# A change to a kernel

A Trainium2 kernel in Tile for eight cores. Each change is traced through the code before it is run; then its result is given, and at the end why.

## The inputs

From the reference program:

~~~python
kernel_name = 'mk_seq_postln_d1_jaxref_r4_88f30e'
~~~

The reference program's inputs, by name, type and shape, before any split over the cores:

~~~text
L0_attn_x: bfloat16 [16, 512, 256]
L0_attn_qkv_w: bfloat16 [768, 256]
L0_attn_proj_w: bfloat16 [256, 256]
L0_attn_proj_b: bfloat16 [256]
L0_attn_slopes: bfloat16 [16]
L0_ffn_routing_W: bfloat16 [8, 256]
L0_ffn_expert_bias: bfloat16 [8]
L0_ffn_sW1: bfloat16 [256, 128]
L0_ffn_sb1: bfloat16 [128]
L0_ffn_sW2: bfloat16 [128, 256]
L0_ffn_sb2: bfloat16 [256]
L0_ffn_rW1: bfloat16 [8, 256, 128]
L0_ffn_rb1: bfloat16 [8, 128]
L0_ffn_rW2: bfloat16 [8, 128, 256]
L0_ffn_rb2: bfloat16 [8, 256]
~~~

## The kernel

This version passes the check below.

~~~python
import math
import ml_dtypes
import numpy as np
from concourse import bass, mybir
from concourse.bass import MemoryType
BF = mybir.dt.bfloat16
F32 = mybir.dt.float32
ACT = mybir.ActivationFunctionType
ALU = mybir.AluOpType
AX = mybir.AxisListType
EXP_SET = "natural_log_exp_and_others"
SILU_SET = "silu_and_others"
GROUPS = [(0, 6), (6, 5), (11, 5)]
GROUP_OF = [g for g, (_, n) in enumerate(GROUPS) for _ in range(n)]
KR = 96
KA = 101
def input_shard_spec():
    return {"L0_attn_x": (("core_a", "core_b", "hbm"), None, None)}
def _constants():
    bf = ml_dtypes.bfloat16
    ident = np.eye(128, dtype=np.float32)
    perm = np.zeros((128, 128), np.float32)
    for j in range(128):
        base, d = j // 16 * 16, j % 16
        perm[base + (d + 8) % 16, j] = 1.0
    inv = (1.0 / 10000.0 ** (np.arange(0, 16, 2, dtype=np.float32) / np.float32(16))).astype(np.float32)
    ang = (np.arange(512, dtype=np.float32)[:, None] * inv[None, :]).astype(np.float32)
    sin = np.tile(np.sin(ang), (1, 2)).T
    cos = np.tile(np.cos(ang), (1, 2)).T
    sgn = np.where(np.arange(16) < 8, -1.0, 1.0)[:, None]
    cost = np.tile(cos, (8, 1))
    sint = np.tile(sin * sgn, (8, 1))
    dist = np.minimum(np.arange(128)[:, None] - np.arange(128)[None, :], 0).astype(np.float32)
    c128 = np.concatenate([ident, perm, cost, sint, dist], axis=1).astype(bf)
    k = np.arange(512)
    krow = np.stack([k % 128, k // 128 * 128, np.ones(512), np.ones(512), np.ones(512)])
    krow = np.tile(krow[:, None, :], (1, 6, 1)).reshape(5, 6 * 512).astype(bf)
    qpos = np.tile(k[None, :].astype(np.float32), (16, 1))
    return np.ascontiguousarray(c128), np.ascontiguousarray(krow), np.ascontiguousarray(qpos)
def kernel(tc, ins, outs):
    nc = tc.nc
    x_in = ins["L0_attn_x"]
    out = outs[0]
    c128_np, krow_np, qpos_np = _constants()
    c128_d = nc.inline_tensor(c128_np, name="c128")
    krow_d = nc.inline_tensor(krow_np, name="krow")
    qpos_d = nc.inline_tensor(qpos_np, name="qpos")
    groups = [list(range(8))]
    with (
        tc.tile_pool(name="const", bufs=1) as cp,
        tc.tile_pool(name="big", bufs=1) as bp,
        tc.tile_pool(name="work", bufs=2) as wp,
        tc.tile_pool(name="dram", bufs=1, space=MemoryType.DRAM) as dp,
        tc.tile_pool(name="ppool", bufs=5) as pp,
        tc.tile_pool(name="ps", bufs=2, space=MemoryType.PSUM) as ps_s,
        tc.tile_pool(name="po", bufs=1, space=MemoryType.PSUM) as ps_o,
        tc.tile_pool(name="ph", bufs=2, space=MemoryType.PSUM) as ps_h,
        tc.tile_pool(name="py", bufs=1, space=MemoryType.PSUM) as ps_y,
        nc.allow_low_precision(reason="bf16 activations"),
        tc.manual_schedule(engines={mybir.EngineType.PE, mybir.EngineType.Activation}),
    ):
        c128 = cp.tile([128, 1408], BF, name="c128t")
        nc.sync.dma_start(out=c128[:], in_=c128_d[:, :])
        ident, perm = c128[:, 0:128], c128[:, 128:256]
        cs_tab = c128[:, 256:1280].rearrange("p (t n) -> p t n", t=2)
        dist = c128[:, 1280:1408]
        xs = bp.tile([128, 8, 256], BF, name="xs")
        xv = x_in[:, :, :].flatten_outer_dims().rearrange("(t p) c -> p t c", p=128)
        nc.scalar.dma_start(out=xs[:, 0:4, :], in_=xv[:, 0:4, :])
        wn = bp.tile([128, 6, 256], BF, name="wn")
        wv = ins["L0_attn_qkv_w"][:, :].rearrange("(t p) c -> p t c", p=128)
        nc.gpsimd.dma_start(out=wn[:, 0:4, :], in_=wv[:, 0:4, :])
        slb = cp.tile([128, 16], BF, name="slb")
        nc.sync.dma_start(out=slb[:], in_=ins["L0_attn_slopes"][:].unsqueeze(0).to_broadcast([128, 16]))
        sl16 = cp.tile([16, 1], BF, name="sl16")
        nc.sync.dma_start(out=sl16[:], in_=ins["L0_attn_slopes"][:].unsqueeze(1))
        qpos = cp.tile([16, 512], F32, name="qpost")
        nc.sync.dma_start(out=qpos[:], in_=qpos_d[:, :])
        kt = bp.tile([128, 2, 3, 512], BF, name="kt")
        nc.scalar.dma_start(out=kt[KR:KA, :, :, :], in_=krow_d[:, :].rearrange("r (b g n) -> r b g n", b=2, g=3))
        nc.scalar.dma_start(out=wn[:, 4:6, :], in_=wv[:, 4:6, :])
        nc.sync.dma_start(out=xs[:, 4:8, :], in_=xv[:, 4:8, :])
        pwn = bp.tile([128, 2, 256], BF, name="pwn")
        nc.sync.dma_start(out=pwn[:], in_=ins["L0_attn_proj_w"][:, :].rearrange("(t p) c -> p t c", p=128))
        pbb = bp.tile([128, 256], BF, name="pbb")
        nc.sync.dma_start(out=pbb[:], in_=ins["L0_attn_proj_b"][:].unsqueeze(0).to_broadcast([128, 256]))
        rwn = cp.tile([8, 256], BF, name="rwn")
        nc.sync.dma_start(out=rwn[:], in_=ins["L0_ffn_routing_W"][:, :])
        ebb = cp.tile([128, 8], BF, name="ebb")
        nc.sync.dma_start(out=ebb[:], in_=ins["L0_ffn_expert_bias"][:].unsqueeze(0).to_broadcast([128, 8]))
        w1 = bp.tile([128, 9, 2, 128], BF, name="w1")
        for e in range(8):
            nc.sync.dma_start(out=w1[:, e, :, :], in_=ins["L0_ffn_rW1"][e, :, :].rearrange("(t p) h -> p t h", p=128))
        nc.sync.dma_start(out=w1[:, 8, :, :], in_=ins["L0_ffn_sW1"][:, :].rearrange("(t p) h -> p t h", p=128))
        w2 = bp.tile([128, 9, 256], BF, name="w2")
        nc.sync.dma_start(out=w2[:, 0:8, :], in_=ins["L0_ffn_rW2"][:, :, :].rearrange("e h d -> h e d"))
        nc.sync.dma_start(out=w2[:, 8, :], in_=ins["L0_ffn_sW2"][:, :])
        b1n = cp.tile([9, 128], BF, name="b1n")
        nc.sync.dma_start(out=b1n[0:8, :], in_=ins["L0_ffn_rb1"][:, :])
        nc.sync.dma_start(out=b1n[8:9, :], in_=ins["L0_ffn_sb1"][:].unsqueeze(0))
        b2 = cp.tile([9, 256], BF, name="b2")
        nc.sync.dma_start(out=b2[0:8, :], in_=ins["L0_ffn_rb2"][:, :])
        nc.sync.dma_start(out=b2[8:9, :], in_=ins["L0_ffn_sb2"][:].unsqueeze(0))
        nc.scalar.preload_act_table_set(EXP_SET)
        qm = bp.tile([128, 16, 1024], BF, name="qm")
        for b in range(2):
            for h0 in range(0, 16, 4):
                nc.gpsimd.memset(qm[0:KR, h0 : h0 + 4, b * 512 : b * 512 + 512].bitcast(mybir.dt.uint32), 0)
        sl8 = cp.tile([128, 16], F32, name="sl8")
        nc.vector.tensor_scalar(sl8[:], slb[:], 8.0, None, op0=ALU.mult)
        c16 = cp.tile([16, 1], F32, name="c16")
        nc.vector.tensor_scalar(c16[:], sl16[:], 32.0, None, op0=ALU.mult)
        cq = cp.tile([16, 512], F32, name="cq")
        arow = cp.tile([16, 5, 512], BF, name="arow")
        nc.vector.tensor_scalar(cq[:], qpos[:], 0.0, c16[:], op0=ALU.mult, op1=ALU.add)
        nc.vector.tensor_copy(arow[:, 0, :], cq[:])
        nc.vector.tensor_copy(arow[:, 1, :], cq[:])
        nc.vector.tensor_scalar(cq[:], qpos[:], c16[:], -1.0, op0=ALU.mult, op1=ALU.mult)
        for i in range(2, 5):
            nc.vector.tensor_copy(arow[:, i, :], cq[:])
            if i < 4:
                nc.vector.tensor_sub(cq[:], cq[:], arow[:, i, :])
        arow_d = dp.tile([16, 5, 512], BF, name="arow_d")
        nc.sync.dma_start(out=arow_d[:], in_=arow[:])
        for b in range(2):
            nc.sync.dma_start(
                out=qm[KR:KA, :, b * 512 : b * 512 + 512], in_=arow_d[:].rearrange("h r n -> r h n")
            )
        edec = bp.tile([128, 16, 128], BF, name="edec")
        vt = bp.tile([128, 8, 16, 17], BF, name="vt")
        nc.vector.memset(vt[:, :, :, 16:17], 1.0)
        cT = bp.tile([9, 4, 256], BF, name="cT")
        nc.vector.memset(cT[:], 1.0)
        wT = bp.tile([128, 2, 1024], BF, name="wT")
        xT = bp.tile([128, 2, 2, 512], BF, name="xT")
        vpT = bp.tile([128, 2, 2, 256], BF, name="vpT")
        def xpose8(dst, srcs, engine):
            t = ps_s.tile([128, 1024], BF, name="s")
            for i, (src, idm) in enumerate(srcs):
                nc.tensor.transpose(t[:, i * 128 : (i + 1) * 128], src, idm)
            if engine == "act":
                nc.scalar.copy(dst, t[:].rearrange("p (a n) -> p a n", a=2))
            else:
                nc.vector.tensor_copy(dst, t[:].rearrange("p (a n) -> p a n", a=2))
        def cchunk(t, cc):
            return t[:, cc * 128 : (cc + 1) * 128]
        def w_pose(half, engine):
            srcs = []
            for cc in range(2):
                for t in (half, 2 + half):
                    for idm in (ident, perm):
                        srcs.append((cchunk(wn[:, t, :], cc), idm))
            xpose8(wT[:, :, half * 512 : half * 512 + 512], srcs, engine)
        def x_pose(b, engine):
            srcs = [(cchunk(xs[:, b * 4 + t, :], cc), ident) for cc in range(2) for t in range(4)]
            xpose8(xT[:, b, :, :], srcs, engine)
        def vp_pose(engine):
            srcs = []
            for w, base in ((wn, 4), (pwn, 0)):
                for cc in range(2):
                    for t in range(2):
                        srcs.append((cchunk(w[:, base + t, :], cc), ident))
            xpose8(vpT[:].rearrange("p a c n -> p a (c n)"), srcs, engine)
        x_pose(0, "act")
        w_pose(0, "dve")
        def rope(b, half, which, pool):
            tmp = wp.tile([128, 2, 512], BF, name="ropetmp")
            if pool == "s":
                t = ps_s.tile([128, 2, 512], F32, name="s")
                parts = [t[:, 0, :], t[:, 1, :]]
            else:
                parts = None
            for r in range(2):
                if parts is None:
                    dst = ps_h.tile([128, 512], F32, name="h")[:]
                else:
                    dst = parts[r]
                col = half * 512 + which * 256 + r * 128
                for cc in range(2):
                    nc.tensor.matmul(
                        dst, lhsT=wT[:, cc, col : col + 128], rhs=xT[:, b, cc, :], start=cc == 0, stop=cc == 1
                    )
                if parts is None:
                    nc.vector.tensor_mul(tmp[:, r, :], dst, cs_tab[:, r, :])
                    yield
            if parts is not None:
                nc.vector.tensor_mul(tmp[:], t[:], cs_tab)
            dense = wp.tile([128, 512], BF, name="dense", bufs=4)
            nc.vector.tensor_add(dense[:], tmp[:, 0, :], tmp[:, 1, :])
            h_lo, h_hi = half * 8, half * 8 + 8
            for g, (g0, n) in enumerate(GROUPS):
                a, z = max(g0, h_lo), min(g0 + n, h_hi)
                if a >= z:
                    continue
                if which == 1:
                    nc.sync.dma_start(
                        out=kt[(a - g0) * 16 : (z - g0) * 16, b, g, :], in_=dense[(a - h_lo) * 16 : (z - h_lo) * 16, :]
                    )
                else:
                    for h in range(a, z):
                        eng = nc.sync if h % 2 == 0 else nc.gpsimd
                        eng.dma_start(
                            out=qm[(h - g0) * 16 : (h - g0) * 16 + 16, h, b * 512 : b * 512 + 512],
                            in_=dense[(h - h_lo) * 16 : (h - h_lo) * 16 + 16, :],
                        )
            yield
        for b in range(2):
            for g, (g0, n) in enumerate(GROUPS):
                if n < 6:
                    nc.gpsimd.memset(kt[64:KR, b, g, :].bitcast(mybir.dt.uint32), 0)
        def vproj(b, pair):
            t = ps_h.tile([128, 2, 256], F32, name="h")
            for i in range(2):
                tok = pair * 2 + i
                for cc in range(2):
                    nc.tensor.matmul(
                        t[:, i, :],
                        lhsT=xT[:, b, cc, tok * 128 : tok * 128 + 128],
                        rhs=vpT[:, 0, cc, :],
                        start=cc == 0,
                        stop=cc == 1,
                    )
            nc.vector.tensor_copy(
                vt[:, b * 4 + pair * 2 : b * 4 + pair * 2 + 2, :, 0:16],
                t[:].rearrange("p t (h d) -> p t h d", h=16),
            )
            yield
        def run(gen):
            for _ in gen:
                pass
        run(rope(0, 0, 1, "s"))
        run(rope(0, 0, 0, "s"))
        w_pose(1, "act")
        vp_pose("act")
        run(rope(0, 1, 1, "s"))
        run(rope(0, 1, 0, "s"))
        for h in range(16):
            nc.scalar.activation(edec[:, h, :], dist, ACT.Exp, scale=sl8[:, h : h + 1])
        run(vproj(0, 0))
        run(vproj(0, 1))
        x_pose(1, "dve")
        xb = bp.tile([128, 8, 256], BF, name="xb")
        for t in range(8):
            nc.gpsimd.tensor_add(xb[:, t, :], xs[:, t, :], pbb[:])
        rwT = cp.tile([128, 2, 8], BF, name="rwT")
        b1T = cp.tile([128, 9], F32, name="b1T")
        def small_pose():
            t = ps_h.tile([128, 512], BF, name="h")
            for cc in range(2):
                nc.tensor.transpose(t[:, cc * 8 : cc * 8 + 8], cchunk(rwn[:], cc), ident[0:8, 0:8])
            nc.tensor.transpose(t[:, 16:25], b1n[:], ident[0:9, 0:9])
            nc.vector.tensor_copy(rwT[:], t[:, 0:16].rearrange("p (c e) -> p c e", c=2))
            nc.vector.tensor_copy(b1T[:], t[:, 16:25])
            yield
        units = [(b, j) for b in range(2) for j in (0, 2)]
        p_tiles = {}
        pv_tiles = {}
        o_tiles = {}
        def scores(n):
            u, h = divmod(n, 16)
            b, j0 = units[u]
            g = GROUP_OF[h]
            q0 = b * 512 + j0 * 128
            s = ps_s.tile([128, 4, 256], F32, name="s")
            for kb in range(4):
                def mm(rows, c0, c1):
                    nc.tensor.matmul(
                        s[:, kb, c0:c1],
                        lhsT=kt[0:rows, b, g, kb * 128 : kb * 128 + 128],
                        rhs=qm[0:rows, h, q0 + c0 : q0 + c1],
                        start=True,
                        stop=True,
                    )
                if kb < j0:
                    mm(KA, 0, 256)
                elif kb == j0:
                    mm(KR, 0, 128)
                    mm(KA, 128, 256)
                else:
                    mm(KR, 0, 256)
            p = pp.tile([128, 1280], BF, name="p")
            nc.scalar.activation(p[:, 0:1024], s[:].rearrange("p k q -> p (k q)"), ACT.Exp, scale=0.25)
            d = p[:, j0 * 256 : j0 * 256 + 768].rearrange("p (a n) -> p a n", a=2)[:, :, 0:128]
            nc.gpsimd.tensor_mul(d, d, edec[:, h, :].unsqueeze(1).to_broadcast([128, 2, 128]))
            p_tiles[n] = p
        def pv(n):
            u, h = divmod(n, 16)
            b, j0 = units[u]
            p = p_tiles.pop(n)
            hb, hi = divmod(h, 8)
            if hi == 0:
                pv_tiles[u] = ps_o.tile([128, 2, 8, 17], F32, name="o")
            o = pv_tiles[u]
            for jq in range(2):
                for kb in range(4):
                    nc.tensor.matmul(
                        o[:, jq, hi, :],
                        lhsT=p[:, kb * 256 + jq * 128 : kb * 256 + jq * 128 + 128],
                        rhs=vt[:, b * 4 + kb, h, :],
                        start=kb == 0,
                        stop=kb == 3,
                    )
            if hi == 7:
                if hb == 0:
                    o_tiles[u] = wp.tile([128, 2, 256], BF, name="osb")
                r = wp.tile([128, 2, 8], F32, name="rsum")
                nc.vector.reciprocal(r[:], o[:, :, :, 16])
                nc.vector.tensor_mul(
                    o_tiles[u][:, :, hb * 128 : hb * 128 + 128].rearrange("p j (h d) -> p j h d", h=8),
                    o[:, :, :, 0:16],
                    r[:].unsqueeze(3).to_broadcast([128, 2, 8, 16]),
                )
        st = {}
        eps = cp.tile([128, 1], F32, name="eps")
        nc.vector.memset(eps[:], 1e-5)
        def layernorm_stats(y, tag):
            mv = wp.tile([128, 2, 2], F32, name="mv" + tag)
            for t in range(2):
                stats = wp.tile([128, 6], F32, name="bst" + tag)
                nc.vector.bn_stats(stats[:], y[:, t, :])
                nc.vector.bn_aggr(mv[:, t, :], stats[:])
            return mv
        def layernorm_rstd(mv, tag):
            rstd = wp.tile([128, 2], F32, name="rstd" + tag)
            nc.scalar.activation(rstd[:], mv[:, :, 1], ACT.Ln, bias=eps[:])
            nc.scalar.activation(rstd[:], rstd[:], ACT.Exp, scale=-0.5)
            return rstd
        def layernorm_apply(dst, y, mv, rstd):
            for t in range(2):
                nc.vector.tensor_scalar(
                    dst[:, t, :], y[:, t, :], mv[:, t, 0:1], rstd[:, t : t + 1], op0=ALU.subtract, op1=ALU.mult
                )
        def post(u, tail=False):
            b, j0 = units[u]
            t0 = b * 4 + j0
            osb = o_tiles[u]
            ot = ps_h.tile([128, 2, 256], BF, name="h")
            for cc in range(2):
                for t in range(2):
                    nc.tensor.transpose(ot[:, cc, t * 128 : t * 128 + 128], cchunk(osb[:, t, :], cc), ident)
            osT = wp.tile([128, 2, 256], BF, name="osT")
            nc.vector.tensor_copy(osT[:], ot[:])
            yield
            y = ps_y.tile([128, 2, 256], F32, name="y")
            nc.tensor.matmul(y[:], lhsT=ident, rhs=xb[:, t0 : t0 + 2, :], start=True, stop=False)
            for t in range(2):
                for cc in range(2):
                    nc.tensor.matmul(
                        y[:, t, :],
                        lhsT=osT[:, cc, t * 128 : t * 128 + 128],
                        rhs=vpT[:, 1, cc, :],
                        start=False,
                        stop=t == 1 and cc == 1,
                    )
            mv = layernorm_stats(y, "a")
            yield
            rstd = layernorm_rstd(mv, "a")
            x1 = wp.tile([128, 2, 256], BF, name="x1")
            layernorm_apply(x1, y, mv, rstd)
            yield
            xt = ps_h.tile([128, 2, 256], BF, name="h")
            for cc in range(2):
                for t in range(2):
                    nc.tensor.transpose(xt[:, cc, t * 128 : t * 128 + 128], cchunk(x1[:, t, :], cc), ident)
            x1T = wp.tile([128, 2, 256], BF, name="x1T")
            nc.vector.tensor_copy(x1T[:], xt[:])
            yield
            lg_ps = ps_h.tile([128, 2, 8], F32, name="h")
            for t in range(2):
                for cc in range(2):
                    nc.tensor.matmul(
                        lg_ps[:, t, :],
                        lhsT=x1T[:, cc, t * 128 : t * 128 + 128],
                        rhs=rwT[:, cc, :],
                        start=cc == 0,
                        stop=cc == 1,
                    )
            lg = wp.tile([128, 2, 8], F32, name="lg")
            nc.vector.tensor_add(lg[:], lg_ps[:], ebb[:].unsqueeze(1).to_broadcast([128, 2, 8]))
            ab = wp.tile([128, 2, 8], F32, name="ab")
            nc.vector.scalar_tensor_tensor(ab[:], lg[:], -1.0, lg[:], op0=ALU.mult, op1=ALU.min)
            yield
            sp = wp.tile([128, 2, 8], F32, name="sp")
            nc.scalar.activation(sp[:], ab[:], ACT.Exp)
            nc.scalar.activation(sp[:], sp[:], ACT.Ln, bias=1.0)
            nc.vector.scalar_tensor_tensor(sp[:], lg[:], 0.0, sp[:], op0=ALU.max, op1=ALU.add)
            yield
            av = wp.tile([128, 2, 8], F32, name="av")
            nc.scalar.activation(av[:], sp[:], ACT.Ln)
            nc.scalar.activation(av[:], av[:], ACT.Exp, scale=0.5)
            cw = wp.tile([128, 2, 8], BF, name="cw")
            for t in range(2):
                mx = wp.tile([128, 8], F32, name="mx")
                nc.vector.max(mx[:], lg[:, t, :])
                nc.vector.scalar_tensor_tensor(
                    cw[:, t, :], lg[:, t, :], mx[:, 1:2], av[:, t, :], op0=ALU.is_ge, op1=ALU.mult
                )
            yield
            yield
            ct_ps = ps_h.tile([8, 256], BF, name="h")
            for t in range(2):
                nc.tensor.transpose(ct_ps[:, t * 128 : t * 128 + 128], cw[:, t, :], ident)
            nc.vector.tensor_copy(cT[0:8, u, :], ct_ps[:])
            yield
            y = ps_y.tile([128, 2, 256], F32, name="y")
            nc.tensor.matmul(y[:], lhsT=ident, rhs=x1[:], start=True, stop=False)
            for t in range(2):
                nc.tensor.matmul(
                    y[:, t, :], lhsT=cT[:, u, t * 128 : t * 128 + 128], rhs=b2[:], start=False, stop=False
                )
            nc.scalar.preload_act_table_set(SILU_SET)
            gs = {}
            def hidden(e):
                hp = ps_h.tile([128, 2, 256], F32, name="h")
                for cc in range(2):
                    nc.tensor.matmul(
                        hp[:, 0, :], lhsT=w1[:, e, cc, :], rhs=x1T[:, cc, :], start=cc == 0, stop=cc == 1
                    )
                if e < 8:
                    for t in range(2):
                        nc.tensor.matmul(
                            hp[:, 1, t * 128 : t * 128 + 128],
                            lhsT=cw[:, t, e : e + 1].to_broadcast([128, 128]),
                            rhs=ident,
                            start=True,
                            stop=True,
                        )
                hs = wp.tile([128, 256], BF, name="hs", bufs=4)
                nc.scalar.activation(hs[:], hp[:, 0, :], ACT.Silu, bias=b1T[:, e : e + 1])
                if e < 8:
                    g = wp.tile([128, 256], BF, name="g", bufs=4)
                    nc.vector.tensor_mul(g[:], hs[:], hp[:, 1, :])
                else:
                    g = hs
                gs[e] = g
            def second(e):
                g = gs.pop(e)
                for t in range(2):
                    nc.tensor.matmul(
                        y[:, t, :], lhsT=g[:, t * 128 : t * 128 + 128], rhs=w2[:, e, :], start=False, stop=e == 7 and t == 1
                    )
            order = [8, 0, 1, 2, 3, 4, 5, 6, 7]
            for i, e in enumerate(order):
                hidden(e)
                if i >= 2:
                    second(order[i - 2])
            second(order[7])
            second(order[8])
            nc.scalar.preload_act_table_set(EXP_SET)
            yield
            mv = layernorm_stats(y, "b")
            yield
            rstd = layernorm_rstd(mv, "b")
            res = wp.tile([128, 2, 256], BF, name="res")
            layernorm_apply(res, y, mv, rstd)
            every = bp.tile([128, 8, 512], BF, name=f"every{u}")
            with tc.collective(replica_groups=groups, shared_outs=[every[:]], sems=1) as cc:
                (recv,) = cc.sems
                inc = cc.remote_dma_broadcast_einops(
                    every[:],
                    res[:].rearrange("p t c -> p (t c)"),
                    remote_sem=recv,
                    repeat="R p f -> S p R f",
                )
                cc.wait_inc(recv, inc, acquire=[every[:]])
            for t in range(2):
                ov = out[:, :, :].rearrange("(r b) (j p) c -> b j p r c", b=2, p=128)[b, j0 + t]
                nc.sync.dma_start(out=ov, in_=every[:, :, t * 256 : t * 256 + 256])
            yield
        def chain(*gens):
            for g in gens:
                yield from g
        def fill_b1():
            yield from small_pose()
            for half in range(2):
                yield from rope(1, half, 1, "h")
                yield from rope(1, half, 0, "h")
            yield from vproj(1, 0)
            yield from vproj(1, 1)
        fillers = []
        LAG = 2
        N = 64
        for n in range(N):
            if n == 1:
                fillers.append(fill_b1())
            if n >= 16 and n % 16 == LAG:
                fillers.append(post(n // 16 - 1))
            scores(n)
            for f in list(fillers):
                if next(f, "end") == "end":
                    fillers.remove(f)
            if n >= LAG:
                pv(n - LAG)
        for n in range(N - LAG, N):
            pv(n)
        for f in fillers:
            run(f)
        run(post(3))
~~~

## The check

Each version is built for the chip and then run in the instruction-level simulator with its race detector on. The run must end, and the outputs must be finite and agree with the reference within bounds. A version can fail by a data race, a semaphore race, a deadlock, NaN or inf, wrong values, a read of memory that it has not written, or a refusal by the build. The simulator fills memory that was never written with NaN and refuses most reads of bytes that still belong to an earlier tile. Tile gives a tile its slot at its first write; tiles of one tag take their slots in the order in which the code first writes them, while other ready work may be reordered; a deadlock over slots is found when the kernel is built.

## Change 1, to the kernel above

~~~diff
--- before.py
+++ after.py
@@ -13,7 +13,6 @@
 GROUPS = [(0, 6), (6, 5), (11, 5)]
 GROUP_OF = [g for g, (_, n) in enumerate(GROUPS) for _ in range(n)]
 KR = 96
-KA = 101
 def input_shard_spec():
     return {"L0_attn_x": (("core_a", "core_b", "hbm"), None, None)}
 def _constants():
@@ -31,20 +30,28 @@
     cost = np.tile(cos, (8, 1))
     sint = np.tile(sin * sgn, (8, 1))
     dist = np.minimum(np.arange(128)[:, None] - np.arange(128)[None, :], 0).astype(np.float32)
-    c128 = np.concatenate([ident, perm, cost, sint, dist], axis=1).astype(bf)
+    hmask = np.zeros((128, 16), np.float32)
+    amask = np.zeros((128, 16), np.float32)
+    amask[KR : KR + 11] = 1.0
+    for g0, n in GROUPS:
+        for i in range(n):
+            hmask[i * 16 : i * 16 + 16, g0 + i] = 1.0
     k = np.arange(512)
-    krow = np.stack([k % 128, k // 128 * 128, np.ones(512), np.ones(512), np.ones(512)])
-    krow = np.tile(krow[:, None, :], (1, 6, 1)).reshape(5, 6 * 512).astype(bf)
-    qpos = np.tile(k[None, :].astype(np.float32), (16, 1))
-    return np.ascontiguousarray(c128), np.ascontiguousarray(krow), np.ascontiguousarray(qpos)
+    krow = np.zeros((32, 512), np.float32)
+    krow[0] = k % 128
+    krow[1] = k // 128 * 128
+    krow[2:11] = 1.0
+    qrow = np.zeros((32, 512), np.float32)
+    qrow[0:2] = 1.0
+    for i in range(9):
+        qrow[2 + i] = -(2.0**i) * (k >> i & 1)
+    pack = lambda *a: np.ascontiguousarray(np.concatenate(a, axis=1).astype(bf))
+    return pack(ident, perm), pack(cost, sint), pack(dist, hmask, amask), pack(krow, qrow)
 def kernel(tc, ins, outs):
     nc = tc.nc
     x_in = ins["L0_attn_x"]
     out = outs[0]
-    c128_np, krow_np, qpos_np = _constants()
-    c128_d = nc.inline_tensor(c128_np, name="c128")
-    krow_d = nc.inline_tensor(krow_np, name="krow")
-    qpos_d = nc.inline_tensor(qpos_np, name="qpos")
+    consts = [nc.inline_tensor(a, name=f"const{i}") for i, a in enumerate(_constants())]
     groups = [list(range(8))]
     with (
         tc.tile_pool(name="const", bufs=1) as cp,
@@ -59,26 +66,30 @@
         nc.allow_low_precision(reason="bf16 activations"),
         tc.manual_schedule(engines={mybir.EngineType.PE, mybir.EngineType.Activation}),
     ):
-        c128 = cp.tile([128, 1408], BF, name="c128t")
-        nc.sync.dma_start(out=c128[:], in_=c128_d[:, :])
-        ident, perm = c128[:, 0:128], c128[:, 128:256]
-        cs_tab = c128[:, 256:1280].rearrange("p (t n) -> p t n", t=2)
-        dist = c128[:, 1280:1408]
+        idp = cp.tile([128, 256], BF, name="idp")
+        nc.sync.dma_start(out=idp[:], in_=consts[0][:, :])
+        ident, perm = idp[:, 0:128], idp[:, 128:256]
         xs = bp.tile([128, 8, 256], BF, name="xs")
         xv = x_in[:, :, :].flatten_outer_dims().rearrange("(t p) c -> p t c", p=128)
         nc.scalar.dma_start(out=xs[:, 0:4, :], in_=xv[:, 0:4, :])
         wn = bp.tile([128, 6, 256], BF, name="wn")
         wv = ins["L0_attn_qkv_w"][:, :].rearrange("(t p) c -> p t c", p=128)
-        nc.gpsimd.dma_start(out=wn[:, 0:4, :], in_=wv[:, 0:4, :])
+        nc.sync.dma_start(out=wn[:, 0:4:2, :], in_=wv[:, 0:4:2, :])
+        cst = cp.tile([128, 2, 512], BF, name="cst")
+        nc.sync.dma_start(out=cst[:], in_=consts[1][:, :].rearrange("p (t n) -> p t n", t=2))
+        nc.scalar.dma_start(out=wn[:, 4:6, :], in_=wv[:, 4:6, :])
+        dm = cp.tile([128, 160], BF, name="dm")
+        nc.sync.dma_start(out=dm[:], in_=consts[2][:, :])
+        dist, hmask, amask = dm[:, 0:128], dm[:, 128:144], dm[:, 144:160]
         slb = cp.tile([128, 16], BF, name="slb")
-        nc.sync.dma_start(out=slb[:], in_=ins["L0_attn_slopes"][:].unsqueeze(0).to_broadcast([128, 16]))
-        sl16 = cp.tile([16, 1], BF, name="sl16")
-        nc.sync.dma_start(out=sl16[:], in_=ins["L0_attn_slopes"][:].unsqueeze(1))
-        qpos = cp.tile([16, 512], F32, name="qpost")
-        nc.sync.dma_start(out=qpos[:], in_=qpos_d[:, :])
-        kt = bp.tile([128, 2, 3, 512], BF, name="kt")
-        nc.scalar.dma_start(out=kt[KR:KA, :, :, :], in_=krow_d[:, :].rearrange("r (b g n) -> r b g n", b=2, g=3))
-        nc.scalar.dma_start(out=wn[:, 4:6, :], in_=wv[:, 4:6, :])
+        nc.scalar.dma_start(out=slb[:], in_=ins["L0_attn_slopes"][:].unsqueeze(0).to_broadcast([128, 16]))
+        nc.sync.dma_start(out=wn[:, 1:4:2, :], in_=wv[:, 1:4:2, :])
+        kt = bp.tile([128, 2, 2, 3, 512], BF, name="kt")
+        qg = bp.tile([128, 2, 3, 512], BF, name="qg")
+        kq = consts[3][:, :].rearrange("r (t n) -> r t n", t=2)
+        for b in range(2):
+            nc.gpsimd.dma_start(out=kt[KR:128, 1, b, :, :], in_=kq[:, 0:1, :].to_broadcast([32, 3, 512]))
+            nc.gpsimd.dma_start(out=qg[KR:128, b, :, :], in_=kq[:, 1:2, :].to_broadcast([32, 3, 512]))
         nc.sync.dma_start(out=xs[:, 4:8, :], in_=xv[:, 4:8, :])
         pwn = bp.tile([128, 2, 256], BF, name="pwn")
         nc.sync.dma_start(out=pwn[:], in_=ins["L0_attn_proj_w"][:, :].rearrange("(t p) c -> p t c", p=128))
@@ -103,111 +114,115 @@
         nc.sync.dma_start(out=b2[8:9, :], in_=ins["L0_ffn_sb2"][:].unsqueeze(0))
         nc.scalar.preload_act_table_set(EXP_SET)
         qm = bp.tile([128, 16, 1024], BF, name="qm")
+        U32 = mybir.dt.uint32
+        warm = cp.tile([128, 512], BF, name="warm")
+        nc.vector.memset(warm[:], 0.0)
         for b in range(2):
-            for h0 in range(0, 16, 4):
-                nc.gpsimd.memset(qm[0:KR, h0 : h0 + 4, b * 512 : b * 512 + 512].bitcast(mybir.dt.uint32), 0)
+            nc.gpsimd.memset(kt[KR:128, 0, b, :, :].bitcast(U32), 0)
+            nc.gpsimd.memset(kt[64:KR, :, b, 1:3, :].bitcast(U32), 0)
+            nc.gpsimd.memset(qg[64:KR, b, 1:3, :].bitcast(U32), 0)
         sl8 = cp.tile([128, 16], F32, name="sl8")
         nc.vector.tensor_scalar(sl8[:], slb[:], 8.0, None, op0=ALU.mult)
-        c16 = cp.tile([16, 1], F32, name="c16")
-        nc.vector.tensor_scalar(c16[:], sl16[:], 32.0, None, op0=ALU.mult)
-        cq = cp.tile([16, 512], F32, name="cq")
-        arow = cp.tile([16, 5, 512], BF, name="arow")
-        nc.vector.tensor_scalar(cq[:], qpos[:], 0.0, c16[:], op0=ALU.mult, op1=ALU.add)
-        nc.vector.tensor_copy(arow[:, 0, :], cq[:])
-        nc.vector.tensor_copy(arow[:, 1, :], cq[:])
-        nc.vector.tensor_scalar(cq[:], qpos[:], c16[:], -1.0, op0=ALU.mult, op1=ALU.mult)
-        for i in range(2, 5):
-            nc.vector.tensor_copy(arow[:, i, :], cq[:])
-            if i < 4:
-                nc.vector.tensor_sub(cq[:], cq[:], arow[:, i, :])
-        arow_d = dp.tile([16, 5, 512], BF, name="arow_d")
-        nc.sync.dma_start(out=arow_d[:], in_=arow[:])
-        for b in range(2):
-            nc.sync.dma_start(
-                out=qm[KR:KA, :, b * 512 : b * 512 + 512], in_=arow_d[:].rearrange("h r n -> r h n")
-            )
+        sv = cp.tile([128, 16], F32, name="sv")
+        nc.vector.scalar_tensor_tensor(sv[:], slb[:], 32.0, amask, op0=ALU.mult, op1=ALU.mult)
+        nc.vector.tensor_add(sv[:], sv[:], hmask)
         edec = bp.tile([128, 16, 128], BF, name="edec")
         vt = bp.tile([128, 8, 16, 17], BF, name="vt")
         nc.vector.memset(vt[:, :, :, 16:17], 1.0)
         cT = bp.tile([9, 4, 256], BF, name="cT")
         nc.vector.memset(cT[:], 1.0)
-        wT = bp.tile([128, 2, 1024], BF, name="wT")
+        wT = bp.tile([128, 2, 4, 256], BF, name="wT")
         xT = bp.tile([128, 2, 2, 512], BF, name="xT")
         vpT = bp.tile([128, 2, 2, 256], BF, name="vpT")
-        def xpose8(dst, srcs, engine):
-            t = ps_s.tile([128, 1024], BF, name="s")
+        wps = ps_h.tile([128, 512], F32, name="h")
+        for i in range(9):
+            nc.tensor.matmul(wps[:], lhsT=warm[:, 0:128], rhs=warm[:], start=True, stop=True)
+        def xpose8(dst, srcs, engine, pool=None, name="s"):
+            t = (pool or ps_s).tile([128, 1024], BF, name=name)
             for i, (src, idm) in enumerate(srcs):
                 nc.tensor.transpose(t[:, i * 128 : (i + 1) * 128], src, idm)
-            if engine == "act":
-                nc.scalar.copy(dst, t[:].rearrange("p (a n) -> p a n", a=2))
-            else:
-                nc.vector.tensor_copy(dst, t[:].rearrange("p (a n) -> p a n", a=2))
+            for i, d in enumerate(dst):
+                e = engine if engine != "both" else ("act" if i % 2 == 0 else "dve")
+                w = 1024 // len(dst)
+                src = t[:, i * w : (i + 1) * w]
+                if len(d.shape) == 3:
+                    src = src.rearrange("p (a n) -> p a n", a=d.shape[1])
+                if e == "act":
+                    nc.scalar.copy(d, src)
+                else:
+                    nc.vector.tensor_copy(d, src)
         def cchunk(t, cc):
             return t[:, cc * 128 : (cc + 1) * 128]
-        def w_pose(half, engine):
+        def w_pose(half, engine, **kw):
             srcs = []
             for cc in range(2):
                 for t in (half, 2 + half):
                     for idm in (ident, perm):
                         srcs.append((cchunk(wn[:, t, :], cc), idm))
-            xpose8(wT[:, :, half * 512 : half * 512 + 512], srcs, engine)
-        def x_pose(b, engine):
+            xpose8([wT[:, cc, :, half * 128 : half * 128 + 128] for cc in range(2)], srcs, engine, **kw)
+        def x_pose(b, engine, **kw):
             srcs = [(cchunk(xs[:, b * 4 + t, :], cc), ident) for cc in range(2) for t in range(4)]
-            xpose8(xT[:, b, :, :], srcs, engine)
-        def vp_pose(engine):
+            xpose8([xT[:, b, cc, :] for cc in range(2)], srcs, engine, **kw)
+        def vp_pose(engine, **kw):
             srcs = []
             for w, base in ((wn, 4), (pwn, 0)):
                 for cc in range(2):
                     for t in range(2):
                         srcs.append((cchunk(w[:, base + t, :], cc), ident))
-            xpose8(vpT[:].rearrange("p a c n -> p a (c n)"), srcs, engine)
-        x_pose(0, "act")
-        w_pose(0, "dve")
-        def rope(b, half, which, pool):
+            xpose8([vpT[:, a, :, :].rearrange("p c n -> p (c n)") for a in range(2)], srcs, engine, **kw)
+        x_pose(0, "both")
+        w_pose(0, "both")
+        def rope(b, g, which, pool, lo=0, hi=512):
+            g0, n = GROUPS[g]
+            R = n * 16
+            w = hi - lo
             tmp = wp.tile([128, 2, 512], BF, name="ropetmp")
+            parts = None
             if pool == "s":
                 t = ps_s.tile([128, 2, 512], F32, name="s")
-                parts = [t[:, 0, :], t[:, 1, :]]
+                parts = [t[0:R, r, 0:w] for r in range(2)]
+            for r in range(2):
+                dst = parts[r] if parts else ps_h.tile([128, 512], F32, name="h")[0:R, 0:w]
+                for cc in range(2):
+                    nc.tensor.matmul(
+                        dst,
+                        lhsT=wT[:, cc, which * 2 + r, g0 * 16 : g0 * 16 + R],
+                        rhs=xT[:, b, cc, lo:hi],
+                        start=cc == 0,
+                        stop=cc == 1,
+                    )
+                if not parts:
+                    nc.vector.tensor_mul(tmp[0:R, r, 0:w], dst, cst[0:R, r, lo:hi])
+                    yield
+            if parts:
+                nc.vector.tensor_mul(tmp[0:R, :, 0:w], t[0:R, :, 0:w], cst[0:R, :, lo:hi])
+            a0, a1 = tmp[0:R, 0, 0:w], tmp[0:R, 1, 0:w]
+            if which == 1:
+                nc.vector.tensor_add(kt[0:R, 0, b, g, lo:hi], a0, a1)
+                if parts:
+                    nc.vector.tensor_add(kt[0:R, 1, b, g, lo:hi], a0, a1)
+                else:
+                    nc.gpsimd.tensor_copy(kt[0:R, 1, b, g, lo:hi], kt[0:R, 0, b, g, lo:hi])
             else:
-                parts = None
-            for r in range(2):
-                if parts is None:
-                    dst = ps_h.tile([128, 512], F32, name="h")[:]
-                else:
-                    dst = parts[r]
-                col = half * 512 + which * 256 + r * 128
-                for cc in range(2):
-                    nc.tensor.matmul(
-                        dst, lhsT=wT[:, cc, col : col + 128], rhs=xT[:, b, cc, :], start=cc == 0, stop=cc == 1
-                    )
-                if parts is None:
-                    nc.vector.tensor_mul(tmp[:, r, :], dst, cs_tab[:, r, :])
+                nc.vector.tensor_add(qg[0:R, b, g, lo:hi], a0, a1)
+            yield
+        def qmask(b, h, lo=0, hi=512):
+            nc.vector.tensor_scalar(
+                qm[:, h, b * 512 + lo : b * 512 + hi],
+                qg[:, b, GROUP_OF[h], lo:hi],
+                sv[:, h : h + 1],
+                None,
+                op0=ALU.mult,
+            )
+        def group(b, g, pool="h"):
+            yield from rope(b, g, 1, pool)
+            yield from rope(b, g, 0, pool)
+            g0, n = GROUPS[g]
+            for h in range(g0, g0 + n):
+                qmask(b, h)
+                if (h - g0) % 2:
                     yield
-            if parts is not None:
-                nc.vector.tensor_mul(tmp[:], t[:], cs_tab)
-            dense = wp.tile([128, 512], BF, name="dense", bufs=4)
-            nc.vector.tensor_add(dense[:], tmp[:, 0, :], tmp[:, 1, :])
-            h_lo, h_hi = half * 8, half * 8 + 8
-            for g, (g0, n) in enumerate(GROUPS):
-                a, z = max(g0, h_lo), min(g0 + n, h_hi)
-                if a >= z:
-                    continue
-                if which == 1:
-                    nc.sync.dma_start(
-                        out=kt[(a - g0) * 16 : (z - g0) * 16, b, g, :], in_=dense[(a - h_lo) * 16 : (z - h_lo) * 16, :]
-                    )
-                else:
-                    for h in range(a, z):
-                        eng = nc.sync if h % 2 == 0 else nc.gpsimd
-                        eng.dma_start(
-                            out=qm[(h - g0) * 16 : (h - g0) * 16 + 16, h, b * 512 : b * 512 + 512],
-                            in_=dense[(h - h_lo) * 16 : (h - h_lo) * 16 + 16, :],
-                        )
-            yield
-        for b in range(2):
-            for g, (g0, n) in enumerate(GROUPS):
-                if n < 6:
-                    nc.gpsimd.memset(kt[64:KR, b, g, :].bitcast(mybir.dt.uint32), 0)
+            yield
         def vproj(b, pair):
             t = ps_h.tile([128, 2, 256], F32, name="h")
             for i in range(2):
@@ -229,16 +244,47 @@
             for _ in gen:
                 pass
         run(rope(0, 0, 1, "s"))
-        run(rope(0, 0, 0, "s"))
-        w_pose(1, "act")
-        vp_pose("act")
-        run(rope(0, 1, 1, "s"))
-        run(rope(0, 1, 0, "s"))
+        run(rope(0, 0, 0, "s", 0, 256))
+        for h in range(2):
+            qmask(0, h, 0, 256)
         for h in range(16):
             nc.scalar.activation(edec[:, h, :], dist, ACT.Exp, scale=sl8[:, h : h + 1])
-        run(vproj(0, 0))
-        run(vproj(0, 1))
-        x_pose(1, "dve")
+        done = set()
+        def startup():
+            for h in range(2, 6):
+                qmask(0, h, 0, 256)
+            done.add(("q", 0, 0, 0))
+            yield
+            vp_pose("dve", pool=ps_h, name="h")
+            yield from vproj(0, 0)
+            yield from vproj(0, 1)
+            done.add(("v", 0))
+            w_pose(1, "dve", pool=ps_h, name="h")
+            for g in range(1, 3):
+                yield from group(0, g)
+                done.add(("q", 0, 0, g))
+                done.add(("q", 0, 2, g))
+            yield from rope(0, 0, 0, "h", 256, 512)
+            for h in range(6):
+                qmask(0, h, 256, 512)
+                if h % 2:
+                    yield
+            done.add(("q", 0, 2, 0))
+            x_pose(1, "dve", pool=ps_h, name="h")
+            yield
+            yield from small_pose()
+            done.add("small")
+            yield from vproj(1, 0)
+            yield from vproj(1, 1)
+            done.add(("v", 1))
+            for g in range(3):
+                yield from group(1, g)
+                done.add(("q", 1, 0, g))
+                done.add(("q", 1, 2, g))
+        prep = startup()
+        def need(key):
+            while key not in done:
+                next(prep, None)
         xb = bp.tile([128, 8, 256], BF, name="xb")
         for t in range(8):
             nc.gpsimd.tensor_add(xb[:, t, :], xs[:, t, :], pbb[:])
@@ -263,21 +309,21 @@
             q0 = b * 512 + j0 * 128
             s = ps_s.tile([128, 4, 256], F32, name="s")
             for kb in range(4):
-                def mm(rows, c0, c1):
+                def mm(biased, c0, c1):
                     nc.tensor.matmul(
                         s[:, kb, c0:c1],
-                        lhsT=kt[0:rows, b, g, kb * 128 : kb * 128 + 128],
-                        rhs=qm[0:rows, h, q0 + c0 : q0 + c1],
+                        lhsT=kt[:, biased, b, g, kb * 128 : kb * 128 + 128],
+                        rhs=qm[:, h, q0 + c0 : q0 + c1],
                         start=True,
                         stop=True,
                     )
                 if kb < j0:
-                    mm(KA, 0, 256)
+                    mm(1, 0, 256)
                 elif kb == j0:
-                    mm(KR, 0, 128)
-                    mm(KA, 128, 256)
+                    mm(0, 0, 128)
+                    mm(1, 128, 256)
                 else:
-                    mm(KR, 0, 256)
+                    mm(0, 0, 256)
             p = pp.tile([128, 1280], BF, name="p")
             nc.scalar.activation(p[:, 0:1024], s[:].rearrange("p k q -> p (k q)"), ACT.Exp, scale=0.25)
             d = p[:, j0 * 256 : j0 * 256 + 768].rearrange("p (a n) -> p a n", a=2)[:, :, 0:128]
@@ -470,26 +516,24 @@
         def chain(*gens):
             for g in gens:
                 yield from g
-        def fill_b1():
-            yield from small_pose()
-            for half in range(2):
-                yield from rope(1, half, 1, "h")
-                yield from rope(1, half, 0, "h")
-            yield from vproj(1, 0)
-            yield from vproj(1, 1)
         fillers = []
         LAG = 2
         N = 64
         for n in range(N):
-            if n == 1:
-                fillers.append(fill_b1())
-            if n >= 16 and n % 16 == LAG:
-                fillers.append(post(n // 16 - 1))
+            u, h = divmod(n, 16)
+            b, j0 = units[u]
+            if u and h == LAG:
+                need("small")
+                fillers.append(post(u - 1))
+            if n >= 2:
+                need(("q", b, j0, GROUP_OF[h]))
             scores(n)
+            next(prep, None)
             for f in list(fillers):
                 if next(f, "end") == "end":
                     fillers.remove(f)
             if n >= LAG:
+                need(("v", units[(n - LAG) // 16][0]))
                 pv(n - LAG)
         for n in range(N - LAG, N):
             pv(n)
~~~

### Trace

1. Hunks in order.
 - `KA` goes.
 - `_constants` now returns four bf16 arrays: ident+perm [128,256], cos+sin [128,1024], dist+hmask+amask [128,160], krow+qrow [32,1024].
 - The load block gets `idp`, `cst`, `dm`; `kt` becomes [128,2,2,3,512]; `qg` [128,2,3,512] is new; `sl16`, `qpos` go.
 - The next hunk drops the `qm` memset, `arow` and its DRAM bounce; adds `warm`, `sv`, memsets on `kt`/`qg`, and nine warm-up matmuls into an "h" tile; re-lays `wT` as [128,2,4,256]; rewrites `xpose8`, `rope`; adds `qmask`, `group`.
 - Then `startup`, `done`, `need` replace the eager preparation and `fill_b1`.
 - `scores` contracts all 128 rows. The main loop advances `prep`.

2. Constants. Is the bias the same? Old rows gave 32·slope·(k%128 + 128·(k//128)) − 32·slope·q, with −32·slope·q split into three bf16 pieces. New: krow rows 0 and 1 meet qrow ones; krow rows 2 to 10 are ones and meet `-(2.0**i) * (k >> i & 1)`, whose sum over i=0..8 is −q for q up to 511. `sv` on rows 96..106 is `slb*32*amask`, so the product is 32·slope·(k−q). Each q factor is a signed power of two times a bf16 slope, exact in bf16, and 384 is exact too. `amask[KR : KR + 11]` covers exactly 2+9 rows. Equal.

3. Layout of the transposed weights. In `w_pose`, sources run cc, then q/k block, then ident/perm, so the 128-column index within a cc half is which*2+r. The copy takes `t[:, i*512:(i+1)*512]` as [128,4,128] into `wT[:, cc, :, half*128:...]`. `rope` reads `wT[:, cc, which * 2 + r, g0 * 16 : g0 * 16 + R]`: matches. `wn[:, 0:4:2, :]` brings blocks 0 and 2, the two that `w_pose(0)` takes; the other DMA brings 1 and 3. Group 0 needs channels 0..95, all in half 0. Group 1 needs 96..175 and group 2 needs 176..255, so half 1 too: `startup` calls `w_pose(1, ...)` before `for g in range(1, 3)`. Group bases 96 and 176 are multiples of 16, so the cos/sin rows starting at partition 0 have the right phase d=p%16. `vp_pose` and `x_pose` fill [128,512] halves in source order, as their readers index them.

4. Are all 128 rows of every matmul operand written? `kt` variant 0: rows 96..127 by `memset(kt[KR:128, 0, b, :, :])`; variant 1: by the krow DMA, rows 11..31 zero. Rows 0..95 for g=0 come from `rope` with R=96. For g=1,2, R=80; `memset(kt[64:KR, :, b, 1:3, :])` clears rows 64..95 of both variants, then `rope` overwrites 64..79. The memset is earlier in the code, and Tile tracks the WAW. `qg` has the same scheme. `qmask` writes all 128 rows of `qm`, which replaces the removed memset: rows of other heads are multiplied by 0 from `hmask`, and all inputs are finite. Unbiased products have zero `kt` rows 96..127, so bias rows of `qm` add nothing. No NaN here.

5. Column coverage. Before the loop, `rope(0,0,0,"s",0,256)` writes `qg` columns 0..255 and `qmask(0, h, 0, 256)` reads only those. Unit 0 (j0=0) reads `qm` columns 0..255. Unit 1 reads 256..511; for group 0 these come from `rope(0, 0, 0, "h", 256, 512)` and six `qmask` calls before `("q",0,2,0)`. The k half of group 0 is done for all 512 columns at once.

6. Loop by hand. n=0: head 0 is ready; then `next(prep)` masks heads 2..5 and adds ("q",0,0,0). n=1: head 1 is ready; prep runs `vp_pose` and the first `vproj`. n=2: key present; prep does the second `vproj`; then `need(("v",0))` advances once, adding the key and going into group 1. pv(0) therefore follows both `vproj` calls. n=6: `need(("q",0,0,1))` drains group 1. n=16 demands ("q",0,2,0). n=18: `need("small")` precedes `post(0)`, so rwT and b1T have their writers first. n=32 demands ("q",1,0,0), and since ("v",1) is added earlier in `startup`, pv(32) at n=34 is covered. n=59 demands ("q",1,2,2). Could `need` spin for ever on an exhausted generator? Every (b, j0, g) triple, both v keys and "small" are added; none is missing.

7. PSUM. Pool "ps": 4 KiB × 2 = four banks; "po" one; "ph" two, py one: eight, as before. The new "h" tiles are at most 2 KiB: [128,1024] bf16 is 2048 bytes, [128,512] fp32 is 2048. `wps` is written nine times with start=True and read by nobody; its slot is released after its last matmul. Each matmul output stays in one bank: rope r=1 starts at 2048 bytes into the "s" tile.

8. Does "both" make ScalarE and VectorE read one bank together? In `x_pose(0, "both")` the 1024 bf16 columns are one 2 KiB bank, ACT reading 0..511 and DVE 512..1023. The Trainium skill's PSUM page says two engines reading the same bank and quadrant collide, reads against reads included. Tile, however, orders any same-bank pair of two engines within a tensor, and `t` is one tile. Ordered.

9. Slot deadlock. Every "h" tile in `startup` is filled and evacuated before its yield: in rope, `tensor_mul(tmp[0:R, r, 0:w], dst, ...)` precedes `yield`; vproj, small_pose and xpose8 likewise. In `post`, "h" tiles are also consumed within one segment. `ropetmp` lives across yields, but only one rope is active, as `prep` is a single generator. `post` takes 13 steps, fewer than 16, so "y" use does not interleave across units. PE and ACT follow code order, in which every producer precedes its consumer. No cycle.

10. Operand legality. The GpSimd `tensor_copy` and memsets touch SBUF only. Memsets start at partitions 64 and 96 over 32 rows; the uint32 bitcast has last dims of 512 bf16. The `qmask` scalar is fp32 [128,1] starting at partition 0, so both SBUF inputs of DVE instructions start in quadrant 0. `tensor_mul` has one PSUM input, with `cst` in SBUF. The krow DMAs are bf16 to bf16 with a repeated source dim, which the skill's DMA page allows for a source; their destinations take partitions from dim 0 only.

11. Space. Growth is about 6 KiB in `kt`, 6 KiB in `qg`, 1 KiB in `warm`, against `dense`, `arow`, `cq`, `qpos` freed, about 13 KiB. The large tiles (`qm` and four `every` at 32 KiB each sum) leave the total far under 208 KiB.

12. Cross-engine order on new reads: `gpsimd.tensor_copy(kt[..,1..], kt[..,0..])` after the DVE add, `qmask` after the add and the two DMAs, `scores` after `qmask`: all ordinary tile dependencies in code order, with no hand-made semaphore changed. The collective is untouched.

13. Weighing. No fault stands. The riskiest new access is `scores` reading all 128 rows of a `qm` that is no longer zeroed; `qmask`'s `qm[:, h, ...]` write, gated by `need(("q", b, j0, GROUP_OF[h]))`, closes it. The forecast is that the version passes; the remaining doubt lies in builder details such as the emptied DRAM pool.

Verdict before the run: it passes the check (chance of passing: 88 in 100).

### Result

The version passed the check.

## Why change 1 passed

A near version read memory that it had not written, or went out of bounds:

~~~text
concourse.bass_interp.WorkerFailure: Worker process crashed during simulation: 1 (exit code 1), 2 (exit code 1), 3 (exit code 1), 4 (exit code 1), 5 (exit code 1), 6 (exit code 1), 7 (exit code 1), 8 (exit code 1)
Worker 1 raised RuntimeError: Attempt to read data for sbuf tensor qm_171 (id: 22) accessed memory that's uninitialized
(The other workers' errors are in this exception's `raised`, and on stderr.)
~~~

From that version to this one:

~~~diff
--- before.py
+++ after.py
@@ -250,13 +250,19 @@
         for h in range(16):
             nc.scalar.activation(edec[:, h, :], dist, ACT.Exp, scale=sl8[:, h : h + 1])
+        done = set()
         def startup():
+            for h in range(2, 6):
+                qmask(0, h, 0, 256)
+            done.add(("q", 0, 0, 0))
+            yield
             vp_pose("dve", pool=ps_h, name="h")
             yield from vproj(0, 0)
-            for h in range(2, 6):
-                qmask(0, h, 0, 256)
             yield from vproj(0, 1)
+            done.add(("v", 0))
             w_pose(1, "dve", pool=ps_h, name="h")
-            yield from group(0, 1)
-            yield from group(0, 2)
+            for g in range(1, 3):
+                yield from group(0, g)
+                done.add(("q", 0, 0, g))
+                done.add(("q", 0, 2, g))
             yield from rope(0, 0, 0, "h", 256, 512)
             for h in range(6):
@@ -264,11 +270,20 @@
                 if h % 2:
                     yield
+            done.add(("q", 0, 2, 0))
             x_pose(1, "dve", pool=ps_h, name="h")
             yield
             yield from small_pose()
+            done.add("small")
+            yield from vproj(1, 0)
+            yield from vproj(1, 1)
+            done.add(("v", 1))
             for g in range(3):
                 yield from group(1, g)
-            yield from vproj(1, 0)
-            yield from vproj(1, 1)
+                done.add(("q", 1, 0, g))
+                done.add(("q", 1, 2, g))
+        prep = startup()
+        def need(key):
+            while key not in done:
+                next(prep, None)
         xb = bp.tile([128, 8, 256], BF, name="xb")
         for t in range(8):
@@ -506,13 +521,18 @@
         N = 64
         for n in range(N):
-            if n == 0:
-                fillers.append(startup())
-            if n >= 16 and n % 16 == LAG:
-                fillers.append(post(n // 16 - 1))
+            u, h = divmod(n, 16)
+            b, j0 = units[u]
+            if u and h == LAG:
+                need("small")
+                fillers.append(post(u - 1))
+            if n >= 2:
+                need(("q", b, j0, GROUP_OF[h]))
             scores(n)
+            next(prep, None)
             for f in list(fillers):
                 if next(f, "end") == "end":
                     fillers.remove(f)
             if n >= LAG:
+                need(("v", units[(n - LAG) // 16][0]))
                 pv(n - LAG)
         for n in range(N - LAG, N):
~~~

The easiest place to break is `scores(n)` reading `qm[:, h, ...]` before any `qmask` for that head is traced. `qm` is no longer zeroed, so `qmask` is its only writer.

In the near version `startup()` was a filler advanced one yield per trip, after `scores(n)`. At n=0 and n=1 it covers `vp_pose`, both `vproj` calls and heads 2..5. From n=2 `group(0, 1)` spends three yields on each of its two ropes, n=2 to 7, so `qmask` for heads 6 and 7 comes at n=8. `scores(6)` is written at n=6, and Tile has no earlier writer to order it behind. The message names `qm_171` as read while "uninitialized"; it names no head, so head 6 is likely.

From n=2 the passing version calls `need(("q", b, j0, GROUP_OF[h]))` before `scores(n)`. At n=6 this drains `prep` until `done.add(("q", 0, 0, g))` for g=1, which follows every `qmask` of that group. `need(("v", ...))` and `need("small")` do the same for `vt` and for `rwT`/`b1T`.

The rule, from the code and the message: a read must be written after its producer in trace order. Generators paced by yields do not ensure that; a key tested before use does.

On a chip. No chip run of this version is shown, and a pass in the simulator leaves that open.

The trace in hindsight. The forecast was right. Step 6 decided it: it ran `prep` trip by trip, put the drain of group 1 at n=6, and checked that every key demanded is added, so `need` cannot spin. Step 4 supplied the other half, that `qmask` writes all 128 rows of `qm`. The pass settles the doubt in step 13 about the emptied DRAM pool; whether the simulator checks the bank split of step 8 is not shown. No step rested on a left-out line.

To carry over. When a zeroing memset goes and a generator advanced one yield per trip becomes the only writer, count its yields to each first write against the trip that reads it, or find the guard that drains it before the read.
